# A change to a kernel

A Trainium2 kernel in raw Bass. Each change is traced through the code before it is run; then its result is given, and at the end why.

## The kernel

This version passes the check below. Parts that the changes do not touch are left out, as marked.

~~~python
from contextlib import ExitStack
import concourse.bass as bass
from concourse import mybir
ALU = mybir.AluOpType
ACT = mybir.ActivationFunctionType
AX_X = mybir.AxisListType.X
F32 = mybir.dt.float32
F16 = mybir.dt.float16
BF16 = mybir.dt.bfloat16
U8 = mybir.dt.uint8
RMAX = bass.bass_isa.ReduceOp.max
RADD = bass.bass_isa.ReduceOp.add
P = 128
NSEQ, SEQ, DM = 8, 512, 512
NT = SEQ // P
KC = DM // P
# ... lines 17 to 20 left out
MH = HID // P
# ... lines 22 to 31 left out
START = 1
ENGINES = ("sync", "gpsimd", "scalar", "vector", "tensor")
class Plan:
    def __init__(self, counter, name, lead, body, last, after=None):
        groups = sorted({g for _, g in lead + body + last})
        self.computed = after.computed if after else {g: counter(f"{name}_computed_{g}") for g in groups}
        self.evacuated = after.evacuated if after else {g: counter(f"{name}_evacuated_{g}") for g in groups}
        self.lists = {"lead": lead, "body": body, "last": last}
        self.base = after.total if after else {g: 0 for g in groups}
        self.n_lead = {g: sum(1 for _, x in lead if x == g) for g in groups}
        self.n_body = {g: sum(1 for _, x in body if x == g) for g in groups}
        self.total = {g: self.start(NSEQ - 1, g) + sum(1 for _, x in last if x == g) for g in groups}
    def group(self, product):
        return next(g for x in ("body", "lead", "last") for n, g in self.lists[x] if n == product)
    def before(self, part, b, product):
        names = [n for n, _ in self.lists[part]]
        at = names.index(product)
# ... lines 49 to 53 left out
    def wait_free(self, eng, part, b, product):
        n = self.before(part, b, product)
        if not (isinstance(n, int) and n == 0):
            eng.wait_ge(self.evacuated[self.group(product)], START + n)
    def wait_computed(self, eng, part, b, product):
        eng.wait_ge(self.computed[self.group(product)], START + self.before(part, b, product) + 1)
    def wait_evacuated(self, eng, part, b, product):
        eng.wait_ge(self.evacuated[self.group(product)], START + self.before(part, b, product) + 1)
class Space:
    def __init__(self, tensor, nbytes):
        self.tensor, self.nbytes, self.at = tensor, nbytes, 0
    def cut(self, shape, dtype, parts=P):
        n = 1
        for s in shape:
            n *= s
        width = 4 if dtype == F32 else (1 if dtype == U8 else 2)
        size = (n * width + 31) // 32 * 32
        v = self.tensor[0:parts, self.at // 2:(self.at + (n * width + 1) // 2 * 2) // 2]
        self.at += size
        assert self.at <= self.nbytes, (self.at, self.nbytes)
        if dtype != F16:
            v = v.bitcast(dtype)
        names = [chr(ord("a") + i) for i in range(len(shape))]
        if len(shape) > 1:
            v = v.rearrange(f"p ({' '.join(names)}) -> p {' '.join(names)}", **dict(zip(names[1:], shape[1:])))
        return v
def program(nc, d, out):
    ctx = ExitStack()
    with ctx:
        def sem(name):
            return ctx.enter_context(nc.semaphore(name))
        counters = []
        def counter(name):
            counters.append(sem(name))
            return counters[-1]
        W_BYTES, WORK_BYTES, TAIL0 = 57344, 95744, 3712
        x_sb = ctx.enter_context(nc.sbuf_tensor("x_sb", [P, NSEQ * NT, DM], F32))
# ... lines 91 to 100 left out
        psum = ctx.enter_context(nc.psum_tensor("psum", [P, 8, 512], F32))
        id_zero, id_done = sem("id_zero"), sem("id_done")
# ... lines 103 to 111 left out
        x_first, x_in = sem("x_first"), sem("x_in")
        def load_x():
            def sync(sp):
                for b in range(NSEQ):
                    sp.dma_start(x_sb[:, b * NT:(b + 1) * NT, :],
                                 d["x"][b].rearrange("(t p) n -> p t n", p=P)).then_inc(x_in if b else x_first, 16)
            parts["sync"].append(sync)
        def phase_start():
            def sync(sp):
                for c in counters:
                    sp.sem_inc(c, START)
# ... lines 123 to 128 stand in the diff
                pool.wait_ge(id_zero, 2)
                for m in (id16, id32):
                    pool.affine_select(out=m[:], in_=m[:], compare_op=ALU.not_equal, fill=1.0, base=0,
                                       pattern=[[-1, P]], channel_multiplier=1).then_inc(id_done, 1)
            parts["sync"].append(sync)
            parts["gpsimd"].append(gpsimd)
        ahead = {}
        FFN0_END, FFN0_WEIGHTS_END = WORK_BYTES - 4 * KC * DM, 2 * (2 * KC * HID + HID + 2 * KC * P + 2 * DM)
        def prepare_attention(L, D, first):
            INNER = NH * D
            OC = INNER // P
# ... lines 140 to 142 left out
            wo = sp_w.cut([2, OC, DM], F16)
# ... lines 144 to 159 left out
            got_q, got_kv, got_c, got_o, scaled, tops, all_tops, recs, hi, bias_mm, consts_done = (
                sem(f"{name}_{n}") for n in
# ... lines 162 to 169 left out
            def load_qkv(sp):
                sp.dma_start(raw_q, d[f"L{L}_wq"].rearrange("(k p) n -> p k n", p=P)).then_inc(got_q, 16)
# ... lines 172 to 179 left out
            def sync(sp):
# ... lines 181 to 185 left out
                sp.dma_start(raw_o, d[f"L{L}_wo"].rearrange("(k p) n -> p k n", p=P)).then_inc(got_o, 16)
# ... lines 187 to 198 left out
            def scalar(act):
                act.wait_ge(recs, 1)
                for i, (raw, w, _, _) in enumerate(mats):
                    act.activation(flat(w[:, 0]), flat(raw), ACT.Copy, scale=rec[:, i:i + 1]).then_inc(hi, 1)
            def vector(dve):
                steps = [0]
                def step(ins):
                    steps[0] += 1
                    ins.then_inc(consts_done, 1)
                    dve.wait_ge(consts_done, steps[0])
# ... lines 209 to 249 left out
            for e, f in zip(ENGINES, (sync, gpsimd, scalar, vector, tensor)):
                parts[e].append(f)
            return dict(wq=wq, wkv=wkv, wo=wo, qbias=qbias, sc_exp=sc_exp, sc_out=sc_out)
        def each_sequence(eng, body):
            with eng.Fori(0, NSEQ - 1) as b:
                body("body", b)
            body("last", NSEQ - 1)
        def earlier(eng, s, b, per, m, back):
            if m >= back:
                eng.wait_ge(s, START + b * per + m - back + 1)
# ... lines 260 to 270 stand in the diff
                norm_counts["steps"] += self.per_steps * NSEQ
                norm_counts["rstds"] += self.per_rstds * NSEQ
# ... lines 273 to 278 stand in the diff
                    self.xn = space.cut([tiles, DM], F32)
                self.stats_done, self.mv_done, self.rstd_steps, self.rstd_done, self.xn_done = norm_sems
            def statistics(self, dve, b):
                c = b + self.seqs
                for t in range(NT):
                    dve.bn_stats(self.stats[:, t, :], x_sb[:, b * NT + t, :]).then_inc(self.stats_done, 1)
                dve.wait_ge(self.stats_done, START + c * NT + NT)
                dve.memset(self.holder, 0.0)
                for t in range(NT):
                    dve.bn_aggr(self.mv[:, t, :], self.stats[:, t, :]).then_inc(self.mv_done, 1)
            def rstds(self, pool, b):
                c, n = b + self.seqs, 0
                rstds = self.rstds0 + b * self.per_rstds
# ... lines 292 to 296 left out
                pool.wait_ge(self.mv_done, START + c * NT + NT)
                var = self.mv[:, :, 1]
# ... lines 299 to 304 stand in the diff
                step(pool.tensor_tensor(self.t1, self.t1, var, ALU.mult))
                step(pool.tensor_tensor(self.t1, self.t1, epsilon[:], ALU.add))
# ... lines 307 to 320 stand in the diff
        att_done = {"units": 0, "items": 0, "splits": 0, "bo": 0}
        att_last = {}
        def at_least(eng, s, n):
            if n > 0:
                eng.wait_ge(s, n)
        def attention(L, D, w, mask):
            INNER = NH * D
            OC = INNER // P
            HPG = P // D
            GPB = 4 // HPG
            NU = 2 * NT
# ... lines 332 to 338 stand in the diff
            xT = s.cut([2, KC, SEQ], F16)
            e = s.cut([2, 8, NKEY], F32)
# ... lines 341 to 344 left out
            assert s.at <= (WORK_BYTES - TAIL0 if L == 0 else ATT1_END), s.at
            (s_full, s_free, smax, less, sexp, t_full, t_hi, t_free, pv_full, rec, pv_free, f_full, f_hi, f_free,
             bo_added) = (att_sems[n] for n in ATT)
            cleared = sem(f"att{L}_cleared")
            wq, wkv, wo = w["wq"], w["wkv"], w["wo"]
            first3 = ((0, 0), (0, 1), (1, 0))
# ... lines 351 to 365 stand in the diff
                def unit(kind, back):
                    if 0 <= at - back < NSEQ * NU:
                        made.append((kind, (at - back) // NU, (at - back) % NU))
                def fillers(names):
                    for name in names:
                        if name == "o" and L == 0:
# ... lines 372 to 379 stand in the diff
                fillers(before_t[n])
                unit("T", 1)
                fillers(after_t.get(n, []))
                unit("PV", 2)
# ... lines 384 to 389 stand in the diff
                    for p in products(it, n):
                        if p[0] in "xqkvo" or p[0] == "wo":
                            item[p] = att_done["items"] + len(item)
                        if p[0] in "xqkvo":
                            split[p] = att_done["splits"] + len(split)
            att_done["units"] += NSEQ * NU
            att_done["items"] += len(item)
# ... lines 397 to 406 stand in the diff
                    for k in range(KC):
                        last = pe.transpose(psum[:, bank(p), k * P:(k + 1) * P], norm.xn[:, t % 2, k * P:(k + 1) * P],
                                            id32[:])
                    last.then_inc(f_full, 1)
                def queries(p, b, j):
                    at_least(pe, f_free, item["x", b, NT - 1] + 1)
# ... lines 413 to 465 left out
                def values(b, u):
                    g0 = U0 + b * NU + u
                    if u == 0:
                        at_least(pe, f_free, max(item[p] for p in item if p[0] == "v" and p[1] == b) + 1)
                    at_least(pe, pv_free, g0)
                    pe.wait_ge(t_free, g0 + 1)
# ... lines 472 to 478 stand in the diff
                def turn_o(p, b, i):
                    room(p)
                    unit = U0 + b * NU + (i if L == 0 else 2 * i + 1)
# ... lines 482 to 495 left out
                for it in turns:
                    for n in range(NU):
                        for p in products(it, n):
                            kind, b, i = p
# ... lines 500 to 517 left out
            def scalar(act):
                def item_hi(p):
                    kind, b, i = p
                    act.wait_ge(f_full, item[p] + 1)
# ... lines 522 to 527 left out
                    elif kind == "k":
                        for h in range(HPG):
                            rows = slice(h * D, (h + 1) * D)
                            last = act.activation(kbd[rows, b % 2, 0, 4 * i:4 * i + 4, h, :],
                                                  psum[rows, bank(p), 0:4 * NKEY].rearrange("p (j k) -> p j k", j=4),
                                                  ACT.Copy)
                    elif kind == "v":
                        n = 512 // D
                        last = act.activation(v[0:NKEY, b % 2, 0, n * i:n * (i + 1), 0:D],
                                              psum[0:NKEY, bank(p), :].rearrange("p (h x) -> p h x", x=D), ACT.Copy)
                    else:
                        t, j0 = (i // 2, 4 * (i % 2)) if L == 0 else (i, 0)
# ... lines 540 to 545 stand in the diff
                    act.activation(e[:, g0 % 2], e[:, g0 % 2], ACT.Exp, scale=w["sc_exp"]).then_inc(sexp, 1)
                def turned_hi(b, u):
                    g0 = U0 + b * NU + u
# ... lines 549 to 554 stand in the diff
                        for p in made:
                            if p in split:
                                item_hi(p)
                            if p[0] == "T":
                                turned_hi(p[1], p[2])
                            if p[0] == "T" or (p[0] == "S" and p[1:] == (0, 0)):
# ... lines 561 to 566 stand in the diff
                    dve.memset(v[:, i, 0].rearrange("p h x -> p (h x)"), 1.0)
                    dve.memset(v[:, i, 1].rearrange("p h x -> p (h x)"), 0.0).then_inc(cleared, 1)
                def less_maximum(b, u):
                    g0 = U0 + b * NU + u
                    i = g0 % 2
                    m = mask[:, u // 2, :] if L == 0 else mask[:, b, :]
# ... lines 573 to 579 left out
                def turned_lo(b, u):
                    g0 = U0 + b * NU + u
                    dve.wait_ge(t_hi, g0 + 1)
                    dve.tensor_tensor(eT[0:NKEY, g0 % 2, 1].rearrange("p h n -> p (h n)"),
                                      psum[0:NKEY, 2:4, :].rearrange("p a n -> p (a n)"),
                                      eT[0:NKEY, g0 % 2, 0].rearrange("p h n -> p (h n)"),
# ... lines 586 to 592 stand in the diff
                    dve.wait_ge(rec, g0 + 1)
                    if L == 0:
                        to = o[:, u % 2].rearrange("p j n -> p (j n)")
                    else:
                        to = o[:, u // 2 % 2, 2 * (u % 2):2 * (u % 2) + 2].rearrange("p j n -> p (j n)")
                    dve.tensor_tensor(to.rearrange("p (a h x) -> p a h x", a=2, h=4), ov[:, :, :, 0:D],
                                      rv.unsqueeze(3).to_broadcast([P, 2, 4, D]), ALU.mult).then_inc(pv_free, 1)
                def item_lo(p):
                    kind, b, i = p
# ... lines 602 to 609 left out
                    elif kind == "k":
                        for h in range(HPG):
                            rows = slice(h * D, (h + 1) * D)
                            last = dve.tensor_tensor(kbd[rows, b % 2, 1, 4 * i:4 * i + 4, h, :],
                                                     psum[rows, bank(p), 0:4 * NKEY].rearrange("p (j k) -> p j k", j=4),
                                                     kbd[rows, b % 2, 0, 4 * i:4 * i + 4, h, :], ALU.subtract)
                    elif kind == "v":
                        n = 512 // D
                        last = dve.tensor_tensor(v[0:NKEY, b % 2, 1, n * i:n * (i + 1), 0:D],
                                                 psum[0:NKEY, bank(p), :].rearrange("p (h x) -> p h x", x=D),
                                                 v[0:NKEY, b % 2, 0, n * i:n * (i + 1), 0:D], ALU.subtract)
                    else:
                        t, j0 = (i // 2, 4 * (i % 2)) if L == 0 else (i, 0)
# ... lines 623 to 630 stand in the diff
                        dve.wait_ge(bo_added, BO0 + b * NT + t + 1)
                    xt = x_sb[:, b * NT + t, :]
                    dve.scalar_tensor_tensor(out=xt, in0=psum[:, bank(p), :],
                                             scalar=out_rows[:, t:t + 1] if L == 0 else w["sc_out"], in1=xt,
                                             op0=ALU.mult, op1=ALU.add).then_inc(f_free, 1)
# ... lines 636 to 643 stand in the diff
                            if p[0] == "S":
                                less_maximum(p[1], p[2])
                            elif p[0] == "T":
                                turned_lo(p[1], p[2])
                            elif p[0] == "PV":
                                divide(p[1], p[2])
                            elif p[0] == "wo":
# ... lines 651 to 662 stand in the diff
                for it in range(NSEQ):
                    for n in range(NU):
                        g0 = U0 + it * NU + n
                        pool.wait_ge(smax, g0 + 1)
                        pool.tensor_tensor(e[:, g0 % 2], e[:, g0 % 2],
                                           mx[:, g0 % 2].unsqueeze(2).to_broadcast([P, 8, NKEY]),
                                           ALU.subtract).then_inc(less, 1)
# ... lines 670 to 676 stand in the diff
            for en, f in zip(ENGINES, (nothing, gpsimd, scalar, vector, tensor)):
                parts[en].append(f)
        bo_in = sem("bo_in")
        ATT1_END = WORK_BYTES - 3 * KC * HID - 2 * NSEQ * 4 * NKEY
        tail = work()
        tail.at = WORK_BYTES - TAIL0
# ... lines 683 to 685 left out
        def prepare_mask(sc_out):
            mask_in, steps = sem("mask_in"), sem("mask_steps")
            def sync(sp):
                sp.dma_start(m8, d["mask0"].rearrange("(t p) k -> p t k", p=P)).then_inc(mask_in, 16)
            def vector(dve):
                n = [0]
                def step(ins):
                    n[0] += 1
                    ins.then_inc(steps, 1)
                    dve.wait_ge(steps, n[0])
# ... lines 696 to 705 left out
        def prepare_ffn0():
# ... lines 707 to 728 left out
            sums, scale, rscale = (small.cut([MH + KC], F32) for _ in range(3))
# ... lines 730 to 733 left out
            pj_scaled, pj_rounded = sem("prep_ffn0_proj_scaled"), sem("prep_ffn0_proj_rounded")
            u_fb_read, u_read, u_ready = (sem(f"prep_ffn0_{n}") for n in ("u_fb_read", "u_read", "u_ready"))
            av, rav, gabs, bmax, btop, G, rG2, gav, g2 = (one[:, i:i + 1] for i in range(9))
            hid_scale = consts[:, 66:66 + MH]
            got, summed, steps, fc_ready, pj_ready, fc_turned, fc_stored, pj_turned, pj_stored, small_mm, v_top, \
                v_all, b_top, b_all, diag_done, bcast, d2_done, bcast2, u_mm, gate_abs = (sem(f"prep_ffn0_{n}") for n in (
# ... lines 740 to 742 left out
            got_fc, got_pj, summed_pj = (sem(f"prep_ffn0_{n}") for n in ("fc_loaded", "proj_loaded", "proj_summed"))
# ... lines 744 to 754 left out
            def scalar(act):
# ... lines 756 to 768 left out
                for m in range(KC):
                    act.activation(raw_pj[:, m, :], raw_pj[:, m, :], ACT.Identity, bias=roundc,
                                   scale=rscale[:, MH + m:MH + m + 1]).then_inc(pj_rounded, 1)
# ... lines 772 to 825 left out
            def vector(dve):
                n = [0]
                def step(ins):
                    n[0] += 1
                    ins.then_inc(steps, 1)
                    dve.wait_ge(steps, n[0])
# ... lines 832 to 871 left out
                dve.reciprocal(rscale[:, MH:MH + KC], scale[:, MH:MH + KC]).then_inc(pj_scaled, 1)
# ... lines 873 to 908 left out
        def ffn0(w):
            s = work()
            norm = Norm(s, double=False)
# ... lines 912 to 926 left out
            def tensor(pe):
                def turn(part, b, seq, i):
                    plan.wait_free(pe, part, b, ("xt01", "xt23")[i])
                    for t in (2 * i, 2 * i + 1):
                        norm.wait_normalised(pe, seq, t)
# ... lines 932 to 970 left out
            def scalar(act):
                def store_x(part, b):
                    for i, pr in enumerate(("xt01", "xt23")):
                        plan.wait_computed(act, part, b, pr)
                        for t in (2 * i, 2 * i + 1):
                            act.activation(xT[:, 0, :, t * P:(t + 1) * P],
                                           psum[:, t % 2, :].rearrange("p (k n) -> p k n", k=KC),
                                           ACT.Copy).then_inc(x_hi, 1)
                def body(part, b):
                    plan.wait_computed(act, part, b, "z")
                    act.activation(zs, psum[:, 7, :], ACT.Copy).then_inc(z_hi, 1)
                    for m in range(MH + 1):
                        if m < MH:
                            plan.wait_computed(act, part, b, f"fc{m}")
                            earlier(act, squared, b, MH, m, 2)
                            act.activation(r[:, m % 2, :], psum[:, 2 + m % 4, :], ACT.Relu,
                                           scale=w["hid_scale"][:, m:m + 1]).then_inc(plan.evacuated[f"f{m % 4}"], 1)
# ... lines 988 to 994 left out
            def vector(dve):
                def store_x_lo(seq, i):
                    for t in (2 * i, 2 * i + 1):
                        dve.wait_ge(x_hi, START + seq * NT + t + 1)
                        last = dve.tensor_tensor(xT[:, 1, :, t * P:(t + 1) * P],
                                                 psum[:, t % 2, :].rearrange("p (k n) -> p k n", k=KC),
                                                 xT[:, 0, :, t * P:(t + 1) * P], ALU.subtract)
                    last.then_inc(plan.evacuated["x"], 1)
                def body(part, b):
# ... lines 1004 to 1008 left out
                    for m in range(MH + 1):
# ... lines 1010 to 1016 left out
                        if m >= 1:
                            dve.wait_ge(sq_hi, START + b * MH + m)
                            dve.tensor_tensor(h[:, 1, m - 1, :], rr[:, (m - 1) % 2, :], h[:, 0, m - 1, :],
                                              ALU.subtract).then_inc(sq_lo, 1)
# ... lines 1021 to 1046 left out
        def prepare_mask1():
# ... lines 1048 to 1051 left out
            mask_in, steps = sem("mask1_in"), sem("mask1_steps")
            def sync(sp):
                sp.dma_start(m8, d["mask1"].to_broadcast([P, NSEQ * NKEY])).then_inc(mask_in, 16)
            def vector(dve):
                dve.wait_ge(mask_in, 16)
                flat = mask.rearrange("p b k -> p (b k)")
                dve.tensor_copy(flat, m8).then_inc(steps, 1)
                dve.wait_ge(steps, 1)
                dve.tensor_scalar(flat, flat, 1.0, -MASKED, ALU.subtract, ALU.mult).then_inc(steps, 1)
                dve.wait_ge(steps, 2)
# ... lines 1062 to 1065 left out
        def prepare_ffn1():
# ... lines 1067 to 1076 left out
            got, summed, steps, all_sums, up, rounded, col_done, col_stored = (sem(f"prep_ffn1_{n}") for n in (
                "loaded", "summed", "steps", "all_sums", "rounded_up", "rounded", "column_sums", "column_sums_stored"))
            early, small, steps16 = sem("prep_ffn1_early"), sem("prep_ffn1_conv"), sem("prep_ffn1_constants")
# ... lines 1080 to 1099 left out
            def wait_piece(eng, i):
                if i == 0:
                    eng.wait_ge(early, 16 * 6)
                if i >= 6:
                    eng.wait_ge(got, 32)
# ... lines 1105 to 1127 left out
            sums_done, recs = sem("prep_ffn1_sums"), sem("prep_ffn1_reciprocals")
            def vector(dve):
                n = [0]
                def step(ins):
                    n[0] += 1
                    ins.then_inc(steps, 1)
                    dve.wait_ge(steps, n[0])
# ... lines 1135 to 1163 left out
        def ffn1(w):
            s, sw, sp = work(), weights(), w["spare"]
            ZR, YR, YC, FB, OB, MISC = 8, 26, 6, 3, 3, 7
# ... lines 1167 to 1170 left out
            xn = s.cut([NT, DM], F32)
# ... lines 1172 to 1176 left out
            norm = Norm(sw, double=False, tiles=0)
# ... lines 1178 to 1181 left out
            (normed, ax_done, scales, sx_done, x_up, xd_done, x_hi, fc_done, conv1, left, added, conv2,
# ... lines 1183 to 1186 left out
                 "absolute", "maxed", "misc_computed", "misc_evacuated", "h_scale_steps", "diag_s",
                 "y_scaled", "hq", "out_computed", "out_evacuated"))
# ... lines 1189 to 1206 stand in the diff
                        if max(0, (seq - 2) * MH + X0 + n) == g:
                            yield seq, i
            def rows(g, at):
                found = [(b, i) for b in range(NSEQ) for i in range(len(at)) if b * MH + at[i] == g]
                return found
# ... lines 1212 to 1221 left out
            pool_rows = [r for r in range(NSEQ * MH) if r % MH in by_pool]
# ... lines 1223 to 1231 left out
            def wait_convolved(eng, r):
                if r % MH in by_pool:
                    eng.wait_ge(added, START + pool_rows.index(r) + 1)
                else:
                    eng.wait_ge(conv3, START + c_at[r] + 1)
            def wait_scaled(eng, b, r):
                if (b, r) in f_dve:
                    eng.wait_ge(scaled_dve, START + f_dve.index((b, r)) + 1)
                else:
                    eng.wait_ge(scaled, START + f_pool.index((b, r)) + 1)
            def wait_z_free(eng, b, r):
                if r >= ZR:
                    eng.wait_ge(z_read, START + b * (MH - 1) + r - ZR + 1)
                elif b and r + MH - ZR == MH - 1:
                    eng.wait_ge(out_done, START + b * NT)
                elif b:
                    eng.wait_ge(z_read, START + (b - 1) * (MH - 1) + r + MH - ZR + 1)
            def normalise(eng, seq, t):
                norm.wait_rstd(eng, seq)
                if seq:
                    eng.wait_ge(misc_done, START + use_at["x", seq - 1, t] + 1)
                eng.tensor_scalar(xn[:, t, :], x_sb[:, seq * NT + t, :], norm.mv[:, t, 0:1],
                                  norm.rstd[:, t:t + 1], ALU.subtract, ALU.mult).then_inc(normed, 1)
# ... lines 1255 to 1277 left out
            def tensor(pe):
# ... lines 1279 to 1286 left out
                def maxima(b):
                    pe.wait_ge(misc_free, START + use_at["max", b])
                    pe.wait_ge(maxed, START + (b + 1) * NP)
# ... lines 1290 to 1298 left out
                def first(g):
                    b, m = row_of(g)
                    if m == 0:
# ... lines 1302 to 1307 stand in the diff
                    last.then_inc(fc_done, 1)
                def second(b, m):
                    if m == 0 and b:
                        pe.wait_ge(out_free, START + b * NT)
                    pe.wait_ge(hq_done, START + b * NP + m // 2 + 1)
                    for t in range(NT):
                        to = psum[:, OB + t, :]
# ... lines 1315 to 1335 left out
            def scalar(act):
                def round_up(seq, tiles):
                    act.wait_ge(sx_done, START + seq + 1)
                    for t in tiles:
                        act.activation(xn[:, t, :], xn[:, t, :], ACT.Identity, bias=w["roundc"],
                                       scale=sx[:, t:t + 1]).then_inc(x_up, 1)
                def store_x(seq, t):
                    act.wait_ge(misc_done, START + use_at["x", seq, t] + 1)
                    if seq >= 2:
                        act.wait_ge(fc_done, START + (seq - 1) * MH)
                    act.activation(xT[:, seq % 2, 0, :, t * P:(t + 1) * P],
                                   psum[:, MISC, :].rearrange("p (k n) -> p k n", k=KC), ACT.Copy).then_inc(x_hi, 1)
                def middle(g):
# ... lines 1349 to 1352 left out
                    act.activation(yc[:, g % YC, :], psum[:, g % FB, :], ACT.Identity,
                                   bias=cb[:, m:m + 1], scale=cw[:, m, 1:2]).then_inc(conv1, 1)
                    if g in pool_rows:
# ... lines 1356 to 1358 left out
                        act.activation(lb[:, 0:SEQ - 1], psum[:, g % FB, 0:SEQ - 1], ACT.Copy,
                                       scale=cw[:, m, 0:1]).then_inc(left, 1)
# ... lines 1361 to 1367 left out
                def absolute(b, p):
                    r = b * MH + 2 * p
                    act.wait_ge(silu, START + r // 2 + 1)
                    if p == 0:
                        if b:
                            act.wait_ge(misc_done, START + use_at["max", b - 1] + 1)
                        to = amax
                    else:
                        if p >= 2:
                            act.wait_ge(maxed, START + b * NP + p - 1)
                        to = ab
                    act.activation(to, y[:, r % YR:r % YR + 2, :], ACT.Abs).then_inc(absd, 1)
                def round_y(b, i):
# ... lines 1381 to 1383 left out
                    act.activation(two, two, ACT.Identity,
                                   bias=w["round16"]).then_inc(hq_done, 1)
                round_up(0, range(NT))
                for t in range(NT):
                    store_x(0, t)
                for g in range(STEPS):
                    if g < NSEQ * MH:
                        middle(g)
                    for b, p in rows(g, silu_at):
                        activate(b, p)
                    for b, i in rows(g, g_at):
                        round_y(b, i)
                    for b, p in rows(g, silu_at):
# ... lines 1397 to 1403 stand in the diff
                    dve.wait_ge(x_hi, START + seq * NT + t + 1)
                    dve.tensor_tensor(xT[:, seq % 2, 1, :, t * P:(t + 1) * P],
                                      psum[:, MISC, :].rearrange("p (k n) -> p k n", k=KC),
                                      xT[:, seq % 2, 0, :, t * P:(t + 1) * P], ALU.subtract).then_inc(misc_free, 1)
                def dequantise_x(seq, t):
                    dve.wait_ge(x_up, START + seq * NT + t + 1)
                    dve.tensor_scalar(xn[:, t, :], xn[:, t, :], ROUND, aa[:, t:t + 1], ALU.subtract, ALU.mult)\
                        .then_inc(xd_done, 1)
                def left_tap(g):
                    dve.wait_ge(conv1, START + g + 1)
                    c = yc[:, g % YC, 1:SEQ]
                    dve.scalar_tensor_tensor(out=c, in0=psum[:, g % FB, 0:SEQ - 1], scalar=cw[:, g % MH, 0:1],
                                             in1=c, op0=ALU.mult, op1=ALU.add).then_inc(conv2, 1)
# ... lines 1417 to 1423 stand in the diff
                    dve.scalar_tensor_tensor(out=c, in0=psum[:, g % FB, 1:SEQ], scalar=cw[:, g % MH, 2:3],
                                             in1=c, op0=ALU.mult, op1=ALU.add).then_inc(conv3, 1)
                def maximum(b, p):
                    dve.wait_ge(absd, START + b * NP + p + 1)
                    if p:
                        if p >= 2:
                            dve.wait_ge(maxed, START + b * NP + p - 1)
                        dve.tensor_tensor(amax, amax, ab, ALU.max).then_inc(maxed, 1)
                    if p == NP - 1:
                        dve.wait_ge(maxed, START + b * NP + NP - 1)
                        dve.tensor_tensor(amax[:, 0, :], amax[:, 0, :], amax[:, 1, :], ALU.max).then_inc(maxed, 1)
# ... lines 1435 to 1459 left out
                def scale_y(b, r):
                    dve.wait_ge(misc_free, START + use_at["spread", b] + 1)
                    dve.wait_ge(silu, START + b * NP + r // 2 + 1)
                    wait_z_free(dve, b, r)
                    dve.tensor_tensor(z[:, r % ZR, :], y[:, (b * MH + r) % YR, :], s_b, ALU.mult).then_inc(scaled_dve, 1)
                def add_to_x(b, t0):
                    for t in (t0, t0 + 1):
                        dve.wait_ge(out_done, START + b * NT + t + 1)
                        xt = x_sb[:, b * NT + t, :]
# ... lines 1469 to 1472 left out
                for t in range(NT):
                    store_x_lo(0, t)
                for g in range(STEPS):
# ... lines 1476 to 1489 stand in the diff
                        if (b, r) in f_dve:
                            scale_y(b, r)
                    for seq, _ in x_events(g, [STATS]):
# ... lines 1493 to 1499 stand in the diff
                    for seq, i in x_events(g, [DEQ, DEQ + 1]):
                        dequantise_x(seq, 2 * i)
                        dequantise_x(seq, 2 * i + 1)
                    if g < NSEQ * MH:
                        if g in pool_rows:
# ... lines 1505 to 1507 left out
            def gpsimd(pool):
                def add_left(g):
                    pool.wait_ge(left, START + pool_rows.index(g) + 1)
                    pool.wait_ge(conv3, START + c_at[g] + 1)
                    c = yc[:, g % YC, 1:SEQ]
                    pool.tensor_tensor(c, c, lb[:, 0:SEQ - 1], ALU.add).then_inc(added, 1)
                def scale_y(b, r):
                    pool.wait_ge(misc_free, START + use_at["spread", b] + 1)
                    pool.wait_ge(silu, START + b * NP + r // 2 + 1)
                    wait_z_free(pool, b, r)
# ... lines 1518 to 1525 stand in the diff
                    for seq, _ in x_events(g, [RSTD]):
                        norm.rstds(pool, seq)
                    for seq, t in x_events(g, [TILES + t for t in range(NT)]):
                        normalise(pool, seq, t)
            def sync(sp):
                for b in range(NSEQ):
                    sp.wait_ge(out_free, START + (b + 1) * NT)
                    sp.dma_start(out[b].rearrange("(t p) n -> p t n", p=P),
                                 x_sb[:, b * NT:(b + 1) * NT, :]).then_inc(stored, 16)
# ... lines 1535 to 1537 left out
        stored = sem("stored")
        meets = [0]
        met = sem("met")
        def meet():
            meets[0] += 1
            n = len(ENGINES) * meets[0]
            for e in ENGINES:
                def one(eng, n=n):
                    eng.drain().then_inc(met, 1)
                    eng.wait_ge(met, n)
# ... lines 1548 to 1627 left out
~~~

## The check

Each version is built for the chip and then run in the instruction-level simulator with its race detector on. The run must end, and the outputs must be finite and agree with the reference within bounds. A version can fail by a data race, a semaphore race, a deadlock, NaN or inf, wrong values, a read of memory that it has not written, or a refusal by the build. The simulator fills memory that was never written with NaN and refuses most reads of bytes that still belong to an earlier tile. The race detector takes semaphore waits and drains, with what follows from them, as order. Queue order serves between TensorE's matmuls and transposes, except in the row-tile case below; on another engine it does not order a compute instruction's write after an earlier compute instruction's read, whatever the distance. It also counts as data races, when nothing orders them, two engines on one PSUM bank and 32-partition quadrant, reads included; two matmuls from different row tiles of one tiling mode into one bank and quadrant; and two Pool instructions in which different Q7 cores both read or both write the same 16 partitions, the cores being counted from each operand's start partition. A wait on an engine's compute instruction covers its earlier compute instructions. Most reads of SBUF or PSUM bytes last written under another tensor's name are refused, padding included.

## Change 1, to the kernel above

~~~diff
--- before.py
+++ after.py
@@ -123,6 +123,7 @@
             def gpsimd(pool):
                 pool.memset(ones[:], 1.0)
                 pool.memset(neghalf[:], -0.5)
+                pool.memset(zero4[:], 0.0)
                 pool.memset(epsilon[:], EPS)
                 for m in (id16, id32):
                     pool.memset(m[:], 0.0).then_inc(id_zero, 1)
@@ -260,11 +261,14 @@
             elif not isinstance(b, int) or b > 0:
                 eng.wait_ge(s, START + b * per)
         norm_sems = [counter(f"norm_{n}") for n in ("stats", "meanvar", "rstd_step", "rstd", "xn")]
-        norm_counts = {"sequences": 0, "steps": 0, "rstds": 0}
+        norm_counts = {"sequences": 0, "steps": 0, "rstds": 0, "offsets": 0}
         class Norm:
-            def __init__(self, space, double, tiles=NT):
+            def __init__(self, space, double, tiles=NT, on_act=False):
                 self.double = double
+                self.on_act = on_act
                 self.seqs = norm_counts["sequences"]
+                self.seqs0 = norm_counts["offsets"]
+                norm_counts["offsets"] += NSEQ if on_act else 0
                 self.steps0, self.rstds0 = norm_counts["steps"], norm_counts["rstds"]
                 self.per_steps, self.per_rstds = (5, 2) if double else (1, 1)
                 norm_counts["sequences"] += NSEQ
@@ -273,6 +277,7 @@
                 self.stats = space.cut([NT, 6], F32)
                 self.mv = space.cut([NT, 2], F32)
                 self.rstd, self.t1, self.t2 = (space.cut([NT], F32) for _ in range(3))
+                self.offset = space.cut([NT], F32)
                 self.holder = space.cut([1], F32)
                 self.tiles = tiles
                 if tiles:
@@ -299,6 +304,8 @@
                 step(pool.tensor_tensor(self.t1, var, epsilon[:], ALU.add))
                 if not self.double:
                     pool.tensor_tensor(self.rstd, self.t1, neghalf[:], ALU.pow).then_inc(self.rstd_done, 1)
+                    if self.on_act:
+                        self.offsets(pool, b)
                     return
                 step(pool.tensor_tensor(self.t2, self.t1, neghalf[:], ALU.pow))
                 step(pool.tensor_tensor(self.t1, self.t2, self.t2, ALU.mult))
@@ -307,14 +314,31 @@
                 pool.tensor_tensor(self.t1, self.t1, neghalf[:], ALU.pow).then_inc(self.rstd_done, 1)
                 pool.wait_ge(self.rstd_done, START + rstds + 1)
                 pool.tensor_tensor(self.rstd, self.t1, self.t2, ALU.mult).then_inc(self.rstd_done, 1)
+                if self.on_act:
+                    self.offsets(pool, b)
             def wait_rstd(self, eng, b):
                 eng.wait_ge(self.rstd_done, START + self.rstds0 + self.per_rstds * (b + 1))
-            def normalise(self, dve, b, t):
-                self.wait_rstd(dve, b)
-                dve.tensor_scalar(self.xn[:, t % self.tiles, :], x_sb[:, b * NT + t, :], self.mv[:, t, 0:1],
+            def offsets(self, pool, b):
+                self.wait_rstd(pool, b)
+                pool.tensor_tensor(self.offset, self.mv[:, :, 0], self.rstd, ALU.mult).then_inc(offset_steps, 1)
+                pool.wait_ge(offset_steps, 2 * (b + self.seqs0) + 1)
+                pool.tensor_tensor(self.offset, zero4[:], self.offset, ALU.subtract).then_inc(offset_steps, 1)
+            def normalise(self, eng, b, t):
+                if self.on_act:
+                    eng.wait_ge(offset_steps, 2 * (b + self.seqs0) + 2)
+                    eng.activation(self.xn[:, t % self.tiles, :], x_sb[:, b * NT + t, :], ACT.Identity,
+                                   bias=self.offset[:, t:t + 1], scale=self.rstd[:, t:t + 1]).then_inc(self.xn_done, 1)
+                    return
+                self.wait_rstd(eng, b)
+                eng.tensor_scalar(self.xn[:, t % self.tiles, :], x_sb[:, b * NT + t, :], self.mv[:, t, 0:1],
                                   self.rstd[:, t:t + 1], ALU.subtract, ALU.mult).then_inc(self.xn_done, 1)
+            def wait_tiles(self, eng, b):
+                eng.wait_ge(self.xn_done, START + (b + self.seqs + 1) * NT)
+                eng.wait_ge(self.mv_done, START + (b + self.seqs + 1) * NT)
             def wait_normalised(self, eng, b, t):
                 eng.wait_ge(self.xn_done, START + (b + self.seqs) * NT + t + 1)
+        offset_steps = sem("norm_offsets")
+        zero4 = ctx.enter_context(nc.sbuf_tensor("zero4", [P, NT], F32))
         ATT = ("s_full", "s_free", "max", "less", "exp", "t_full", "t_hi", "t_free", "pv_full", "reciprocal", "pv_free",
                "f_full", "f_hi", "f_free", "bo_added")
         att_sems = {n: sem(f"att_{n}") for n in ATT}
@@ -332,7 +356,7 @@
             OW = D + 1
             CPU = OC // 2
             s = work()
-            norm = Norm(s, double=(L == 0), tiles=2)
+            norm = Norm(s, double=(L == 0), tiles=2, on_act=True)
             kbd = s.cut([2, 2, OC, HPG, NKEY], F16)
             v = s.cut([2, 2, NH, OW], F16)
             q = s.cut([2, 2, OC, SEQ], F16)
@@ -351,15 +375,15 @@
             U0, BO0 = att_done["units"], att_done["bo"]
             NK, NV = OC // 4, INNER // 512
             if L == 0:
-                x_at = {0: (0, 1), 1: (2, 3)}
-                before_t = {0: ["x0"], 1: ["x2", "wo"], 2: ["q0"], 3: ["wo"], 4: ["q3"], 5: ["wo"], 6: ["q5"], 7: ["wo"]}
-                after_t = {0: ["o", "x1"], 1: ["o", "x3"], 2: ["o", "v0"], 3: ["o", "q2"], 4: ["o"], 5: ["o", "v1"],
-                           6: ["o"], 7: ["o", "q7"]}
-                after_pv = {0: ["k0"], 1: ["k1"], 2: ["q1"], 4: ["q4"], 6: ["q6"]}
+                before_t = {0: ["wo"], 1: ["x2"], 2: ["wo"], 3: ["q1"], 4: ["wo"], 5: ["q3"], 6: ["wo"], 7: ["q6"]}
+                after_t = {0: ["o", "x0"], 1: ["o", "x3"], 2: ["o"], 3: ["o", "q2"], 4: ["o"], 5: ["o", "q4"],
+                           6: ["o", "q5"], 7: ["o", "q7"]}
+                after_pv = {0: ["x1"], 1: ["q0"], 2: ["v0"], 4: ["k0"], 6: ["k1"], 7: ["v1"]}
             else:
-                before_t = {0: ["x0"], 1: ["wo"], 2: ["q0"], 3: ["wo"], 4: ["q2"], 5: ["wo"], 6: ["q3"], 7: ["wo"]}
-                after_t = {0: ["o", "x1"], 1: ["x3"], 2: ["o"], 3: ["q1"], 4: ["o"], 6: ["o"]}
-                after_pv = {0: ["x2"], 1: ["k0"], 2: ["v0"]}
+                before_t = {0: ["wo"], 1: ["x2"], 2: ["wo"], 3: ["q0"], 4: ["wo"], 5: ["q1"], 6: ["wo"], 7: ["q3"]}
+                after_t = {0: ["o", "x0"], 2: ["o"], 4: ["o"], 5: ["q2"], 6: ["o"]}
+                after_pv = {0: ["x1"], 1: ["x3"], 2: ["v0"], 3: ["k0"]}
+            STATS = 3 if L == 0 else 5
             def products(it, n):
                 at = it * NU + n
                 made = []
@@ -372,8 +396,8 @@
                             unit("o", 3)
                         elif name == "o" and at >= 4 and (at - 4) // 2 < NSEQ * NT:
                             made.append(("o", (at - 4) // 2 // NT, (at - 4) // 2 % NT))
-                        elif name == "wo" and at >= 5 and (at - 5) // 2 < NSEQ * NT:
-                            made.append(("wo", (at - 5) // 2 // NT, (at - 5) // 2 % NT))
+                        elif name == "wo" and at >= 6 and (at - 6) // 2 < NSEQ * NT:
+                            made.append(("wo", (at - 6) // 2 // NT, (at - 6) // 2 % NT))
                         elif name not in ("o", "wo") and 0 <= it + 1 < NSEQ:
                             made.append((name[0], it + 1, int(name[1])))
                 unit("S", 0)
@@ -384,6 +408,7 @@
                 fillers(after_pv.get(n, []))
                 return made
             turns = range(-1, NSEQ + 1)
+            RING = 2 if L == 0 else 3
             item, split = {}, {}
             for it in turns:
                 for n in range(NU):
@@ -397,10 +422,10 @@
             att_done["splits"] += len(split)
             att_last[L] = max(item[p] for p in item if p[0] in "qkv") + 1
             def bank(p):
-                return 6 + item[p] % 2
+                return 8 - RING + item[p] % RING
             def tensor(pe):
                 def room(p):
-                    at_least(pe, f_free, item[p] - 1)
+                    at_least(pe, f_free, item[p] - RING + 1)
                 def turn_x(p, b, t):
                     room(p)
                     norm.wait_normalised(pe, b, t)
@@ -472,7 +497,9 @@
                     for h in range(8):
                         hh = 8 * (u % 2) + h
                         for n, (vi, ei) in enumerate(first3):
-                            last = pe.matmul(psum[:, 4 + h // 4, (h % 4) * OW:(h % 4 + 1) * OW],
+                            to = psum[:, 4 + h // 4, (h % 4) * OW:(h % 4 + 1) * OW] if L == 0 else \
+                                psum[:, 4, h * OW:(h + 1) * OW]
+                            last = pe.matmul(to,
                                              eT[0:NKEY, g0 % 2, ei, h, :], v[0:NKEY, b % 2, vi, hh, :],
                                              start=(n == 0), stop=(n == 2))
                     last.then_inc(pv_full, 1)
@@ -540,6 +567,8 @@
                         last = act.activation(oT[:, t % 2, 0, j0:j0 + 4, :], got.rearrange("p (j n) -> p j n", j=4),
                                               ACT.Copy)
                     last.then_inc(f_hi, 1)
+                    if kind == "x" and i < NT - 2:
+                        norm.normalise(act, b, i + 2)
                 def exponentials(b, u):
                     g0 = U0 + b * NU + u
                     act.wait_ge(less, g0 + 1)
@@ -549,6 +578,8 @@
                     act.wait_ge(t_full, g0 + 1)
                     act.activation(eT[0:NKEY, g0 % 2, 0].rearrange("p h n -> p (h n)"),
                                    psum[0:NKEY, 2:4, :].rearrange("p a n -> p (a n)"), ACT.Copy).then_inc(t_hi, 1)
+                norm.normalise(act, 0, 0)
+                norm.normalise(act, 0, 1)
                 for it in turns:
                     for n in range(NU):
                         made = products(it, n)
@@ -561,6 +592,9 @@
                                 for q_ in made:
                                     if q_[0] == "S":
                                         exponentials(q_[1], q_[2])
+                        if n == 7 and it + 2 < NSEQ:
+                            norm.normalise(act, it + 2, 0)
+                            norm.normalise(act, it + 2, 1)
             def vector(dve):
                 dve.memset(kbd.rearrange("p i a j h k -> p (i a j h k)"), 0.0)
                 for i in range(2):
@@ -586,7 +620,10 @@
                                       ALU.subtract).then_inc(t_free, 1)
                 def divide(b, u):
                     g0 = U0 + b * NU + u
-                    ov = psum[:, 4:6, 0:4 * OW].rearrange("p a (h x) -> p a h x", x=OW)
+                    if L == 0:
+                        ov = psum[:, 4:6, 0:4 * OW].rearrange("p a (h x) -> p a h x", x=OW)
+                    else:
+                        ov = psum[:, 4, 0:8 * OW].rearrange("p (a h x) -> p a h x", a=2, x=OW)
                     rv = rinv[:, g0 % 2].rearrange("p (a h) -> p a h", a=2)
                     dve.wait_ge(pv_full, g0 + 1)
                     dve.reciprocal(rv, ov[:, :, :, D]).then_inc(rec, 1)
@@ -623,8 +660,6 @@
                         last = dve.tensor_tensor(oT[:, t % 2, 1, j0:j0 + 4, :], got.rearrange("p (j n) -> p j n", j=4),
                                                  oT[:, t % 2, 0, j0:j0 + 4, :], ALU.subtract)
                     last.then_inc(f_free, 1)
-                    if kind == "x" and i < NT - 2:
-                        norm.normalise(dve, b, i + 2)
                 def add_to_x(p, b, t):
                     dve.wait_ge(f_full, item[p] + 1)
                     if L == 0:
@@ -636,8 +671,6 @@
                 if L == 0:
                     dve.wait_ge(x_first, 16)
                 norm.statistics(dve, 0)
-                norm.normalise(dve, 0, 0)
-                norm.normalise(dve, 0, 1)
                 for it in turns:
                     for n in range(NU):
                         for p in products(it, n):
@@ -651,12 +684,11 @@
                                 add_to_x(p, p[1], p[2])
                             else:
                                 item_lo(p)
-                        if n == 3 and it + 2 < NSEQ:
+                        if n == STATS and it + 2 < NSEQ:
                             if L == 0 and it == -1:
                                 dve.wait_ge(x_in, 16 * (NSEQ - 1))
+                            norm.wait_tiles(dve, it + 1)
                             norm.statistics(dve, it + 2)
-                        if n in (6, 7) and it + 2 < NSEQ:
-                            norm.normalise(dve, it + 2, n - 6)
             def gpsimd(pool):
                 norm.rstds(pool, 0)
                 norm.rstds(pool, 1)
@@ -670,7 +702,7 @@
                         if L == 0 and n < NT:
                             xt = x_sb[:, it * NT + n, :]
                             pool.tensor_tensor(xt, xt, bo_b, ALU.add).then_inc(bo_added, 1)
-                        if n == 3 and it + 2 < NSEQ:
+                        if n == STATS and it + 2 < NSEQ:
                             norm.rstds(pool, it + 2)
             def nothing(sp):
                 pass
@@ -1189,18 +1221,19 @@
             scaled_dve, z_read = counter("ffn1_y_scaled_by_vector"), counter("ffn1_z_read")
             cw, cb = w["cw"], w["cb"]
             NP, LAST = MH // 2, NSEQ - 1
-            by_pool = [3, 4, 5, 6, 7, 8, 10]
-            X0 = 8
-            STATS, RSTD, TILES, SCALE, ROUNDS, DEQ = 3, 3, 4, 9, 10, 12
-            TURNS = [MH + n - X0 for n in (8, 10, 12, 13)]
+            by_pool = [1, 3, 5, 7, 9, 11, 13]
+            LEAD, X0 = 3, 5
+            STATS, RSTD, TILES, MAXES, SCALE, ROUNDS, DEQ = 3, 4, 5, 7, 11, 12, 13
+            TURNS = [MH + n - X0 for n in (8, 10, 12, 14)]
             silu_at = [2 * p + 3 for p in range(NP)]
-            max_at = [2 * p + 4 for p in range(NP)]
-            MAXIMA, HSCALE, SPREAD, STORE = MH + 4, MH + 5, MH + 6, MH + 7
+            max_at = [2 * p + 5 for p in range(NP)]
+            HSCALE, STORE = MH + 5, MH + 7
+            MAXIMA, SPREAD = MH + 3 + LEAD, MH + 5 + LEAD
             f_at = [MH + 8 + 3 * r // 4 for r in range(MH)]
-            g_at = [f_at[2 * i + 1] + 1 for i in range(NP)]
-            s_at = [g_at[r // 2] + 1 + r % 2 for r in range(MH)]
-            ADD = s_at[MH - 1] + 1
-            STEPS = LAST * MH + ADD + 2
+            g_at = [f_at[2 * i + 1] + 2 for i in range(NP)]
+            s_at = [g_at[r // 2] + 1 + LEAD + r % 2 for r in range(MH)]
+            ADD = s_at[MH - 1] - LEAD + 1
+            STEPS = LAST * MH + s_at[MH - 1] + 2
             def x_events(g, at):
                 for seq in range(1, NSEQ):
                     for i, n in enumerate(at):
@@ -1302,6 +1335,8 @@
                         pe.wait_ge(misc_free, START + use_at["x", b, NT - 1] + 1)
                     if g >= FB:
                         pe.wait_ge(conv3, START + c_at[g - FB] + 1)
+                        if g - FB in pool_rows:
+                            pe.wait_ge(left, START + pool_rows.index(g - FB) + 1)
                     for n in range(2 * KC):
                         last = pe.matmul(psum[:, g % FB, :], w["w1"][:, n % KC, m * P:(m + 1) * P],
                                          xT[:, b % 2, n // KC, n % KC, :], start=(n == 0), stop=(n == 2 * KC - 1))
@@ -1397,7 +1432,7 @@
                         absolute(b, p)
                     for seq, i in x_events(g, [ROUNDS, ROUNDS + 1]):
                         round_up(seq, (2 * i, 2 * i + 1))
-                    for seq, t in x_events(g, TURNS):
+                    for seq, t in x_events(g, [n - 1 for n in TURNS]):
                         store_x(seq, t)
             def vector(dve):
                 def store_x_lo(seq, t):
@@ -1417,7 +1452,6 @@
                 def right_tap(g):
                     if g in pool_rows:
                         dve.wait_ge(conv1, START + g + 1)
-                        dve.wait_ge(left, START + pool_rows.index(g) + 1)
                     else:
                         dve.wait_ge(conv2, START + dve_rows.index(g) + 1)
                     c = yc[:, g % YC, 0:SEQ - 1]
@@ -1476,14 +1510,14 @@
                     b0, n = divmod(g, MH)
                     if 1 <= g <= NSEQ * MH and g - 1 not in pool_rows:
                         right_tap(g - 1)
-                    for seq, t in x_events(g, [n + 1 for n in TURNS]):
+                    for seq, t in x_events(g, [n - 1 for n in TURNS]):
                         store_x_lo(seq, t)
-                    for b, p in rows(g, max_at):
-                        maximum(b, p)
                     for b, _ in rows(g, [HSCALE]):
                         hidden_scale(b)
                     for b, _ in rows(g, [STORE]):
                         store_scales(b)
+                    for b, p in rows(g, max_at):
+                        maximum(b, p)
                     for b, i in rows(g, [ADD, ADD + 1]):
                         add_to_x(b, 2 * i)
                     for b, r in rows(g, f_at):
@@ -1493,7 +1527,7 @@
                         if seq > 1:
                             dve.wait_ge(normed, START + seq * NT)
                         norm.statistics(dve, seq)
-                    for seq, t in x_events(g, [TILES + t + 1 for t in range(NT)]):
+                    for seq, t in x_events(g, [MAXES + t for t in range(NT)]):
                         maximum_of_x(dve, seq, t)
                     for seq, _ in x_events(g, [SCALE]):
                         scale_x(dve, seq)
@@ -1518,8 +1552,8 @@
                     pool.tensor_tensor(z[:, r % ZR, :], y[:, (b * MH + r) % YR, :], s_b, ALU.mult).then_inc(scaled, 1)
                 for g in range(STEPS):
                     b0, n = divmod(g, MH)
-                    if g in pool_rows:
-                        add_left(g)
+                    if g - 1 in pool_rows:
+                        add_left(g - 1)
                     for b, r in rows(g, f_at):
                         if (b, r) in f_pool:
                             scale_y(b, r)
~~~

### Trace

1. Hunks in order.
- Pool memsets `zero4`.
- `Norm` gains `on_act`, `seqs0`, an `offset` cut, `offsets`, `wait_tiles`, and an ACT form of `normalise`; semaphore `offset_steps` and tensor `zero4` are new.
- Attention: new filler tables, `wo` lag 5 to 6, `STATS` 3 or 5, `RING` 2 or 3, `bank` and `room`, PV of L1 in bank 4 only, `divide` to match.
- Normalise calls move from DVE to ACT; DVE statistics get `wait_tiles`.
- ffn1: new step constants, `by_pool`, and `LEAD`; PE `first` waits `left`; `store_x` and `store_x_lo` one or two steps earlier; `right_tap` loses its `left` wait; `maximum` moves; `add_left` comes a step later.

2. Is `zero4` written before its first read? `pool.memset(zero4[:], 0.0)` stands before the memsets that raise `id_zero`, and Pool then does `pool.wait_ge(id_zero, 2)`. That wait covers the earlier memset. `zero4[:]` and `offset` are both [128,4] F32 in SBUF, legal for Pool.

3. Do the `offset_steps` counts agree? It is a plain `sem`, starting at 0, and its waits carry no START. In L0 seqs0=0: b=0 makes 1 then 2, b=7 makes 15 then 16. In L1 seqs0=8: b=0 waits 17 between the two operations and ACT waits 18. ffn0 and ffn1 add nothing. The counts match.

4. Can statistics or Pool overwrite `mv`, `rstd` or `offset` while they are still read? At `n == STATS`, DVE runs `norm.wait_tiles(dve, it + 1)`. For it=-1 this asks xn_done for START+4 (seqs=0), all four tiles of sequence 0; for it=5 it asks START+28. Statistics follow, and Pool's `rstds` waits for their `mv_done`, so Pool's writes are ordered too. The `mv_done` half of `wait_tiles` orders reuse of `stats`. Closed on every trip.

5. Is the two-slot `xn` safe on ACT? `normalise(act, b, i + 2)` follows `item_hi` of x_i, which waited `f_full`, so PE has read slot i%2. At n==7 the slots were last read by x2 and x3, both met at n=1 in either layer. Could this deadlock? x0 and x1 stand at n=0, normalising tiles 2 and 3 there; DVE waits only at n=3 or 5. ACT at n=7 needs Pool's offsets from n=3 or 5. No cycle appears.

6. Can Pool's `bo_b` add meet ACT's read of `x_sb`? For sequence 7, `wait_tiles` never runs, but ACT's `normalise(7,3)` precedes ACT's x3 evacuation, on which q, then S, then `smax` of unit 56 depend. Pool waits `smax` before adding. Ordered.

7. Banks in attention. L0: items use 6 and 7, and `room` waits item-1 as before. L1: items use 5, 6, 7 and `room` waits item-2, the release of the item three back. PV in L1 needs 8·OW columns of bank 4; `divide` reads the same columns. D is not printed in these lines; with 16 heads and the four q products of L1, D is 32, so OW=33 and 264 columns fit. Bank 5 is no longer touched by PV.

8. The `wo` lag: tile k is at step 2k+6, an even n, and every even n lists `wo`. Tile 31 is at 68, which is it=8, n=4, inside `turns`. L1's `o` for tile k+2, reusing the `oT` slot, comes at 2k+8, after the `wo` of tile k on PE; `f_full` carries that to ACT. In L0 the reuse begins at 2k+7, also after it.

9. Space: `offset` adds 32 bytes to each Norm and `zero4` 16 bytes. HID, NKEY and several cuts are left out, so the total cannot be formed.

10. ffn1, `right_tap` for a Pool row. Does anything keep ACT and DVE apart on the fc bank? Take g=1, now in `by_pool`, so bank 1%3=1. ACT's `middle(1)` issues:
`act.activation(yc[:, g % YC, :], psum[:, g % FB, :], ...).then_inc(conv1, 1)`, then for a Pool row `act.activation(lb[:, 0:SEQ - 1], psum[:, g % FB, 0:SEQ - 1], ACT.Copy, ...).then_inc(left, 1)`.
Both read bank 1, all quadrants. DVE's `right_tap(1)` now waits only `dve.wait_ge(conv1, START + g + 1)`, i.e. START+2, then reads `in0=psum[:, g % FB, 1:SEQ]`, bank 1 again. The conv1 increment belongs to the first activation. The second one follows it and is not covered.

11. Could the reverse order close it, with the `lb` activation waiting for conv3 of row 1? Lines 1356 to 1358 are left out, but the diff does not change them. In the passing version `right_tap(g)` waited `left` of g, and an ACT wait on conv3 of g before raising `left` would have deadlocked there. A wait on an earlier row's `added` would leave row g open. So neither order exists between the two reads. The deleted line `dve.wait_ge(left, START + pool_rows.index(g) + 1)` was the edge.

12. Does the new PE wait help? `pe.wait_ge(left, START + pool_rows.index(g - FB) + 1)` in `first` protects bank reuse by PE three rows later. It says nothing between ACT and DVE on the current row. Pool's `add_left` waits both `left` and conv3, which protects `lb` and `yc`, not the bank. The Trainium skill's PSUM page (PSUM — Partial Sum Buffer) states that ScalarE and VectorE reads of one bank and quadrant collide even when both are reads, and the check counts that too. It recurs for rows 3 and 5 and in every sequence.

13. Other ffn1 moves, briefly. With MH=16, DVE's `store_x_lo` at n-1 waits for a PE turn at step n; PE's `first(n)` needs conv3 of row n-3, already issued by DVE. `ADD` is two steps before the last `second`; PE's `first(ADD+2)` needs row ADD-1, whose right tap precedes `add_to_x`. HSCALE at MH+5 against MAXIMA at MH+6 is similar. The PE loop and `use_at` are left out, so this rests there, and no hang is visible.

14. Weighing: the attention rework holds through `wait_tiles`, `f_full` and `offset_steps`. The ffn1 bank conflict is unordered on every schedule, with ACT's `lb` read issued straight after the very instruction that releases DVE. No value error or hang is seen before it. The forecast is a race report on an fc PSUM bank between the ACT left-tap read and the DVE right-tap read.

Verdict before the run: it fails with a data race (chance of passing: 4 in 100).

### Result

The version failed with a data race.

~~~text
PsumBankConflict: PSUM bank conflict (core 0): DVE READ(psum) and the earlier Activation READ(psum) both use PSUM bank 1, partitions 0-31, and nothing orders them: the earlier instruction is Activation instruction #1034 and engine DVE is only synchronized with Activation instructions through #1033.
Prior Instruction I-3229 : ACT Activation out=[dt.float32@w_mem_set+13448:[[14336, 128], [1, 511]]] in=[dt.float32@psum_set+512:[[4096, 128], [1, 511]], 0, dt.float32@cwb_set+3:[[64, 128], [1, 1]], 0] func=ActivationFunctionType.Copy  update:S[ffn1_left_scaled]++1
Current Instruction I-7521 : DVE TensorScalarPtr wait:S[ffn1_conv_mid]>=3 out=[dt.float32@work_mem_set+20992:[[23936, 128], [1, 511]]] in=[dt.float32@psum_set+513:[[4096, 128], [1, 511]], dt.float32@cwb_set+5:[[64, 128], [1, 1]], dt.float32@work_mem_set+20992:[[23936, 128], [1, 511]]] op0=AluOpType.mult reverse0=False op1=AluOpType.add reverse1=False apply_transpose=False is_tensor_scalar_addr=False is_scalar_tensor_tensor=True is_tensor_tensor_scan=False negate_second_output=False  update:S[ffn1_conv_right]++1
~~~

## Trying a fix

Steps 10 to 12 found this fault. Activation #1034 is the `lb` copy that raises `left`; `conv_mid>=3` is `right_tap(1)` waiting for `conv1` at START+2, covering only #1033. Both read bank 1. Restoring the deleted `left` wait supplies the edge for every Pool row.

~~~diff
--- before.py
+++ after.py
@@ -1453,4 +1453,5 @@
                     if g in pool_rows:
                         dve.wait_ge(conv1, START + g + 1)
+                        dve.wait_ge(left, START + pool_rows.index(g) + 1)
                     else:
                         dve.wait_ge(conv2, START + dve_rows.index(g) + 1)
~~~

The restored wait puts the right tap after the second Activation read of its bank, in all Pool rows. Its count follows `pool_rows`, so the new `by_pool` keeps it right. A deadlock is unlikely: any wait before the `lb` copy likely concerns an earlier Pool row, whose right tap DVE has already issued. The remaining risk is a later fault in the moved ffn1 steps, whose `use_at` and PE loop are not printed. Chance of passing: 85 in 100.

The patched version deadlocked.

~~~text
DeadlockException: Deadlock detected!
simulate(): machine quiescent with 12 timeline(s) still parked — deadlock:
  Core 0: DVE waits for ACT, ACT waits for DVE.
  The program has branches, so an instruction said to be still to come may never run.
  Core 0: DVE is stuck at I-7551 (TensorTensor, kernel.py:1440): ffn1_x_hi (Sem223) is 5 and must be >= 6. ACT I-3273 (Activation, kernel.py:1381) would add 1, but comes 1 instruction after I-3271, where ACT is stuck; 27 more instructions would add to it.
  Core 0: ACT is stuck at I-3271 (Activation, kernel.py:1414): ffn1_maxed (Sem232) is 1 and must be >= 2. DVE I-7553 (TensorTensor, kernel.py:1466) would add 1, but comes 1 instruction after I-7551, where DVE is stuck; 63 more instructions would add to it.
  Core 0: PE is stuck at I-20416 (EventSemaphore, just before kernel.py:1341): ffn1_conv_right (Sem
~~~

### A second try, on top of the first

The race is gone; a deadlock it hid now shows. DVE I-7551 is `store_x_lo(1, 0)` at step 7, wanting `x_hi` 6. ACT's `store_x(1, 0)` follows I-3271 in that step: `absolute(0, 2)`, wanting `maxed` 2. Only `maximum(0, 1)` raises it, at step 2*1+5=7 on DVE, behind `store_x_lo`. The change's `max_at` and `n - 1` together closed this cycle; PE's line is cut. `store_x_lo` at `n` (8, 10, 12, 14) follows `maximum` and precedes the next turn. `SPREAD` at 24 is 8 modulo 16, like the first turn, so in later sequences `store_scales`, at 7, would depend on the order of the left-out PE loop. `SPREAD` one earlier, at 23, puts the spread ahead of that turn, matching DVE's order.

~~~diff
--- before.py
+++ after.py
@@ -1229,5 +1229,5 @@
             max_at = [2 * p + 5 for p in range(NP)]
             HSCALE, STORE = MH + 5, MH + 7
-            MAXIMA, SPREAD = MH + 3 + LEAD, MH + 5 + LEAD
+            MAXIMA, SPREAD = MH + 3 + LEAD, MH + 4 + LEAD
             f_at = [MH + 8 + 3 * r // 4 for r in range(MH)]
             g_at = [f_at[2 * i + 1] + 2 for i in range(NP)]
@@ -1512,5 +1512,5 @@
                     if 1 <= g <= NSEQ * MH and g - 1 not in pool_rows:
                         right_tap(g - 1)
-                    for seq, t in x_events(g, [n - 1 for n in TURNS]):
+                    for seq, t in x_events(g, TURNS):
                         store_x_lo(seq, t)
                     for b, _ in rows(g, [HSCALE]):
~~~

DVE now issues `maximum` at step 7 before waiting for step 7's `store_x`, so ACT's `absolute` is released. The low half at `n` still precedes the next turn, two steps on. The spread at 23 needs `hidden_scale` at 21, which needs the maxima at 22; PE reaches 23 once row 20 is convolved on DVE at 21, so no cycle appears. The risk is `use_at` and the PE order, which are left out and likely follow the constants. Chance of passing: 77 in 100.

The patched version passed the check.

The pass confirms that the race and the hang are both gone; no chip ran it. The `SPREAD` move guesses at the left-out PE loop and no run tested it alone. "Only `maximum(0, 1)` raises it" is too strict: 63 more instructions would, all behind it on DVE. The low half now stands at `n`, not at the change's `n - 1`. The restored wait makes the new `left` wait in `first` redundant: `conv3` of a Pool row implies it.

## Why change 1 failed

The rule is that two engines may not use one PSUM bank and quadrant unordered, reads included; it comes from the check and the message, and the Trainium skill's PSUM page agrees. Before the change the `left` wait kept DVE behind both ACT reads.

The hang has its own rule: where two engines wait on each other, at least one must issue what the other needs before its own wait. Before the change `max_at` at 2p+4 put `maximum(b, p - 1)` a step ahead of `absolute(b, p)`, and `store_x_lo` stood at `n + 1`.

A chip would be exposed to the race too: that page measured ScalarE and VectorE reads of one bank and quadrant raising `PSUM_COLLISION`, with mostly wrong data. Overlap in this kernel is likely, since `conv1` releases DVE as ACT goes on to its second read; not run.

The trace in hindsight. The deciding steps are 10 and 11, which name the pair that the message prints. Step 11 had to argue around left-out lines, and the message settles that doubt: nothing in them orders the pair. Step 12 rightly saw that the new PE wait protects only reuse of the bank.

Step 13 is where the trace fell short. It set `store_x_lo` against PE's turns but not against `maximum` and `absolute`, and so saw no hang; the second run shows one, in printed lines. Its remaining claims rest on the left-out PE loop and `use_at`. The patched version's pass supports them only with `store_x_lo` and `SPREAD` moved.

Step 1 is loose on one point: for tile 3 the turn moved from 13 to 14, so its `store_x` stays at step 13 instead of coming earlier. Step 7 infers D=32: `hh` gives the 16 heads and the L1 tables give the four q products, but no printed line or message gives D or the width of a q product. The space sum left open in step 9 is settled: the failing version was built and ran as far as ffn1, and the patched version changes no cut, so the allocations fit.

To carry over. When a wait is dropped, moved or replaced so that only a wait on an earlier increment of the same engine remains, list every instruction that engine issues after that increment, up to and including the one that makes the later increment. Check whether one still uses the PSUM bank and quadrant that the waiting engine touches, even if both only read, and whether another wait orders the two. When steps are shifted, also list the order of waits and increments on every engine involved, within a step and across steps, and look for a cycle.
